# Moving the source one-hot construction of the edge-count phase from the Vector engine to the Scalar engine, with its new semaphore, batching and buffer alias

A Trainium2 kernel in raw Bass, reviewed for correctness before it was run.

## The reference

~~~python
import numpy as np
import jax
import jax.numpy as jnp
def _softmax(x, axis=-1):
    return jax.nn.softmax(x, axis=axis)
def _gelu(x):
    return jax.nn.gelu(x, approximate=True)
def _silu(x):
    return jax.nn.silu(x)
def _sigmoid(x):
    return jax.nn.sigmoid(x)
def _layernorm(x, axis=-1, eps=1e-05):
    m = jnp.mean(x, axis=axis, keepdims=True)
    v = jnp.var(x, axis=axis, keepdims=True)
    return (x - m) / jnp.sqrt(v + eps)
def _scatter_add(tgt, idx, src, axis=0):
    return tgt.at[idx].add(src)
def _segment_sum(src, seg, n):
    return jax.ops.segment_sum(src, seg, n)
kernel_name = 'mk_gps_d1_gnn_r8_a7daae'
def setup_inputs(seed: int=0):
    np.random.seed(seed)
    _w = jnp.asarray
    def _rec_inputs():
        import jax
        import jax.numpy as jnp
        _gk = jax.random.key(seed)
        x = -0.0001126 + 1 * jax.random.normal(jax.random.fold_in(_gk, 1), (1250, 768), jnp.float32)
        src = jax.random.randint(jax.random.fold_in(_gk, 2), (20000,), 0, 1250, jnp.int32)
        dst = jax.random.randint(jax.random.fold_in(_gk, 3), (20000,), 0, 1250, jnp.int32)
        _o = jnp.argsort(dst, stable=True)
        src = src[_o]
        dst = dst[_o]
        return (x, src, dst)
    x, src, dst = _rec_inputs()
    def _L0_gnn_setup():
        import jax, jax.numpy as jnp
        import numpy as np
        N = 1250
        E = 20000
        D = 768
        H1, C1 = (4, 192)
        H2, C2 = (2, 96)
        EPS = 1e-05
        NEG_SLOPE = 0.2
        def layer_norm(x, g, b):
            mu = x.mean(-1, keepdims=True)
            var = ((x - mu) ** 2).mean(-1, keepdims=True)
            return (x - mu) * jax.lax.rsqrt(var + EPS) * g + b
        def gat_conv(x, src, dst, W, a_src, a_dst, bias, H, C, n):
            h = (x @ W).reshape(n, H, C)
            s_src = (h * a_src).sum(-1)
            s_dst = (h * a_dst).sum(-1)
            e = jax.nn.leaky_relu(s_src[src] + s_dst[dst], NEG_SLOPE)
            emax = jax.ops.segment_max(e, dst, num_segments=n)
            ee = jnp.exp(e - emax[dst])
            denom = jax.ops.segment_sum(ee, dst, num_segments=n)
            alpha = ee / denom[dst]
            out = jax.ops.segment_sum(alpha[:, :, None] * h[src], dst, num_segments=n)
            return out.reshape(n, H * C) + bias
        key = jax.random.key(seed)
        ks = jax.random.split(key, 16)
        sd = 1.0 / np.sqrt(D)
        inp = {'x': jax.random.normal(ks[0], (N, D), jnp.float32), 'edge_index': jax.random.randint(ks[1], (2, E), 0, N, jnp.int64), 'norm_g': jnp.ones((D,), jnp.float32), 'norm_b': jnp.zeros((D,), jnp.float32), 'W1': jax.random.normal(ks[2], (D, H1 * C1), jnp.float32) * sd, 'a_src1': jax.random.normal(ks[3], (H1, C1), jnp.float32) * sd, 'a_dst1': jax.random.normal(ks[4], (H1, C1), jnp.float32) * sd, 'b1': jnp.zeros((H1 * C1,), jnp.float32), 'W2': jax.random.normal(ks[5], (H1 * C1, H2 * C2), jnp.float32) * sd, 'a_src2': jax.random.normal(ks[6], (H2, C2), jnp.float32) * sd, 'a_dst2': jax.random.normal(ks[7], (H2, C2), jnp.float32) * sd, 'b2': jnp.zeros((H2 * C2,), jnp.float32), 'Wu': jax.random.normal(ks[8], (D + H2 * C2, D), jnp.float32) / np.sqrt(D + H2 * C2), 'bu': jnp.zeros((D,), jnp.float32)}
        return inp
    _L0_gnn_all = _L0_gnn_setup()
    _L0_gnn_in = {k: v for k, v in _L0_gnn_all.items() if k in ('norm_g', 'norm_b', 'W1', 'a_src1', 'a_dst1', 'b1', 'W2', 'a_src2', 'a_dst2', 'b2', 'Wu', 'bu')}
    del _L0_gnn_all
    def _L0_mix_setup():
        import jax, jax.numpy as jnp
        import numpy as np
        NUM_HEADS = 12
        def _reference_tuple_inner(x, w_qkv, w_proj, b_proj):
            B, S, E = x.shape
            H = NUM_HEADS
            D = E // H
            qkv = (x @ w_qkv).reshape(B, S, 3, H, D).transpose(2, 0, 3, 1, 4)
            q, k, v = (qkv[0], qkv[1], qkv[2])
            q = jax.nn.elu(q) + 1.0
            k = jax.nn.elu(k) + 1.0
            kv = jnp.einsum('bhsd,bhse->bhde', k, v)
            k_sum = jnp.sum(k, axis=-2)
            z = 1.0 / jnp.einsum('bhsd,bhd->bhs', q, k_sum)
            out = jnp.einsum('bhsd,bhde->bhse', q, kv) * z[..., None]
            out = out.transpose(0, 2, 1, 3).reshape(B, S, E)
            out = out @ w_proj + b_proj
            return (out, kv)
        key = jax.random.key(seed)
        k1, k2, k3 = jax.random.split(key, 3)
        B, S, E = (8, 512, 768)
        x = jax.random.normal(k1, (B, S, E), dtype=jnp.float32)
        w_qkv = jax.random.normal(k2, (E, 3 * E), dtype=jnp.float32) * 0.02
        w_proj = jax.random.normal(k3, (E, E), dtype=jnp.float32) * 0.02
        b_proj = jnp.zeros((E,), dtype=jnp.float32)
        return {'x': x, 'w_qkv': w_qkv, 'w_proj': w_proj, 'b_proj': b_proj}
    _L0_mix_all = _L0_mix_setup()
    _L0_mix_in = {k: v for k, v in _L0_mix_all.items() if k in ('w_qkv', 'w_proj', 'b_proj')}
    del _L0_mix_all
    def _L0_ffn_setup():
        import jax, jax.numpy as jnp
        import numpy as np
        B, S, D = (4, 1024, 768)
        E = 8
        H = 768
        HS = 384
        TOPK_ROUTED = 2
        key = jax.random.key(seed)
        ks = jax.random.split(key, 10)
        w = lambda k, shape: jax.random.normal(k, shape, dtype=jnp.float32) * 0.02
        return {'x': jax.random.normal(ks[0], (B, S, D), dtype=jnp.float32), 'router_w': w(ks[1], (D, E)), 'w_gate': w(ks[2], (E, D, H)), 'w_up': w(ks[3], (E, D, H)), 'w_down': w(ks[4], (E, H, D)), 'ws_gate': w(ks[5], (D, HS)), 'ws_up': w(ks[6], (D, HS)), 'ws_down': w(ks[7], (HS, D)), 'sg_w': w(ks[8], (D, 1)), 'sg_b': jnp.zeros((1,), jnp.float32)}
    _L0_ffn_all = _L0_ffn_setup()
    _L0_ffn_in = {k: v for k, v in _L0_ffn_all.items() if k in ('router_w', 'w_gate', 'w_up', 'w_down', 'ws_gate', 'ws_up', 'ws_down', 'sg_w', 'sg_b')}
    del _L0_ffn_all
    return {'x': x, 'src': src, 'dst': dst, 'L0_gnn_norm_g': _L0_gnn_in['norm_g'], 'L0_gnn_norm_b': _L0_gnn_in['norm_b'], 'L0_gnn_W1': _L0_gnn_in['W1'], 'L0_gnn_a_src1': _L0_gnn_in['a_src1'], 'L0_gnn_a_dst1': _L0_gnn_in['a_dst1'], 'L0_gnn_b1': _L0_gnn_in['b1'], 'L0_gnn_W2': _L0_gnn_in['W2'], 'L0_gnn_a_src2': _L0_gnn_in['a_src2'], 'L0_gnn_a_dst2': _L0_gnn_in['a_dst2'], 'L0_gnn_b2': _L0_gnn_in['b2'], 'L0_gnn_Wu': _L0_gnn_in['Wu'], 'L0_gnn_bu': _L0_gnn_in['bu'], 'L0_mix_w_qkv': _L0_mix_in['w_qkv'], 'L0_mix_w_proj': _L0_mix_in['w_proj'], 'L0_mix_b_proj': _L0_mix_in['b_proj'], 'L0_ffn_router_w': _L0_ffn_in['router_w'], 'L0_ffn_w_gate': _L0_ffn_in['w_gate'], 'L0_ffn_w_up': _L0_ffn_in['w_up'], 'L0_ffn_w_down': _L0_ffn_in['w_down'], 'L0_ffn_ws_gate': _L0_ffn_in['ws_gate'], 'L0_ffn_ws_up': _L0_ffn_in['ws_up'], 'L0_ffn_ws_down': _L0_ffn_in['ws_down'], 'L0_ffn_sg_w': _L0_ffn_in['sg_w'], 'L0_ffn_sg_b': _L0_ffn_in['sg_b']}
def reference(x, src, dst, L0_gnn_norm_g, L0_gnn_norm_b, L0_gnn_W1, L0_gnn_a_src1, L0_gnn_a_dst1, L0_gnn_b1, L0_gnn_W2, L0_gnn_a_src2, L0_gnn_a_dst2, L0_gnn_b2, L0_gnn_Wu, L0_gnn_bu, L0_mix_w_qkv, L0_mix_w_proj, L0_mix_b_proj, L0_ffn_router_w, L0_ffn_w_gate, L0_ffn_w_up, L0_ffn_w_down, L0_ffn_ws_gate, L0_ffn_ws_up, L0_ffn_ws_down, L0_ffn_sg_w, L0_ffn_sg_b):
    import jax
    import jax.numpy as jnp
    def _L0_gnn_ref(x, edge_index, norm_g, norm_b, W1, a_src1, a_dst1, b1, W2, a_src2, a_dst2, b2, Wu, bu):
        import jax, jax.numpy as jnp
        import numpy as np
        N = 1250
        E = 20000
        D = 768
        H1, C1 = (4, 192)
        H2, C2 = (2, 96)
        EPS = 1e-05
        NEG_SLOPE = 0.2
        def layer_norm(x, g, b):
            mu = x.mean(-1, keepdims=True)
            var = ((x - mu) ** 2).mean(-1, keepdims=True)
            return (x - mu) * jax.lax.rsqrt(var + EPS) * g + b
        def gat_conv(x, src, dst, W, a_src, a_dst, bias, H, C, n):
            h = (x @ W).reshape(n, H, C)
            s_src = (h * a_src).sum(-1)
            s_dst = (h * a_dst).sum(-1)
            e = jax.nn.leaky_relu(s_src[src] + s_dst[dst], NEG_SLOPE)
            emax = jax.ops.segment_max(e, dst, num_segments=n)
            ee = jnp.exp(e - emax[dst])
            denom = jax.ops.segment_sum(ee, dst, num_segments=n)
            alpha = ee / denom[dst]
            out = jax.ops.segment_sum(alpha[:, :, None] * h[src], dst, num_segments=n)
            return out.reshape(n, H * C) + bias
        loops = jnp.arange(N, dtype=edge_index.dtype)
        src = jnp.concatenate([edge_index[0], loops])
        dst = jnp.concatenate([edge_index[1], loops])
        x_norm = layer_norm(x, norm_g, norm_b)
        out1 = gat_conv(x_norm, src, dst, W1, a_src1, a_dst1, b1, H1, C1, N)
        out2 = gat_conv(out1, src, dst, W2, a_src2, a_dst2, b2, H2, C2, N)
        combined = jnp.concatenate([x, out2], axis=-1)
        return combined @ Wu + bu
    def _L0_mix_ref(x, w_qkv, w_proj, b_proj):
        import jax, jax.numpy as jnp
        import numpy as np
        NUM_HEADS = 12
        def _reference_tuple_inner(x, w_qkv, w_proj, b_proj):
            B, S, E = x.shape
            H = NUM_HEADS
            D = E // H
            qkv = (x @ w_qkv).reshape(B, S, 3, H, D).transpose(2, 0, 3, 1, 4)
            q, k, v = (qkv[0], qkv[1], qkv[2])
            q = jax.nn.elu(q) + 1.0
            k = jax.nn.elu(k) + 1.0
            kv = jnp.einsum('bhsd,bhse->bhde', k, v)
            k_sum = jnp.sum(k, axis=-2)
            z = 1.0 / jnp.einsum('bhsd,bhd->bhs', q, k_sum)
            out = jnp.einsum('bhsd,bhde->bhse', q, kv) * z[..., None]
            out = out.transpose(0, 2, 1, 3).reshape(B, S, E)
            out = out @ w_proj + b_proj
            return (out, kv)
        return _reference_tuple_inner(x, w_qkv, w_proj, b_proj)[0]
    def _L0_ffn_ref(x, router_w, w_gate, w_up, w_down, ws_gate, ws_up, ws_down, sg_w, sg_b):
        import jax, jax.numpy as jnp
        import numpy as np
        B, S, D = (4, 1024, 768)
        E = 8
        H = 768
        HS = 384
        TOPK_ROUTED = 2
        probs = jax.nn.softmax(x @ router_w, axis=-1)
        gates, idx = jax.lax.top_k(probs, TOPK_ROUTED)
        gates = gates / jnp.sum(gates, axis=-1, keepdims=True)
        n_exp = router_w.shape[1]
        dense_g = jnp.sum(jax.nn.one_hot(idx, n_exp, dtype=x.dtype) * gates[..., None], axis=-2)
        g = jax.nn.silu(jnp.einsum('bsd,edh->bseh', x, w_gate))
        u = jnp.einsum('bsd,edh->bseh', x, w_up)
        expert_out = jnp.einsum('bseh,ehd->bsed', g * u, w_down)
        routed = jnp.einsum('bse,bsed->bsd', dense_g, expert_out)
        shared = jax.nn.silu(x @ ws_gate) * (x @ ws_up) @ ws_down
        alpha = jax.nn.sigmoid(x @ sg_w + sg_b)
        return alpha * shared + (1.0 - alpha) * routed
    edge_index = jnp.stack([src, dst])
    xn = _layernorm(x, axis=-1)
    x = x + _L0_gnn_ref(xn, edge_index, L0_gnn_norm_g, L0_gnn_norm_b, L0_gnn_W1, L0_gnn_a_src1, L0_gnn_a_dst1, L0_gnn_b1, L0_gnn_W2, L0_gnn_a_src2, L0_gnn_a_dst2, L0_gnn_b2, L0_gnn_Wu, L0_gnn_bu) + _L0_mix_ref(xn[None], L0_mix_w_qkv, L0_mix_w_proj, L0_mix_b_proj)[0]
    x = x + _L0_ffn_ref(_layernorm(x, axis=-1)[None], L0_ffn_router_w, L0_ffn_w_gate, L0_ffn_w_up, L0_ffn_w_down, L0_ffn_ws_gate, L0_ffn_ws_up, L0_ffn_ws_down, L0_ffn_sg_w, L0_ffn_sg_b)[0]
    return x
_drawn_inputs = setup_inputs
def setup_inputs(seed=0):
    import zlib
    import numpy as np
    out = dict(_drawn_inputs(seed))
    spreads = {'L0_gnn_norm_g': (1.0, 0.6),
     'L0_gnn_norm_b': (0.0, 0.1),
     'L0_gnn_b1': (0.0, 0.1),
     'L0_gnn_b2': (0.0, 0.1),
     'L0_gnn_bu': (0.0, 0.1),
     'L0_mix_b_proj': (0.0, 0.1)}
    factors = {'L0_gnn_a_src1': 4.553,
     'L0_gnn_a_dst1': 8.0,
     'L0_gnn_a_src2': 8.0,
     'L0_gnn_a_dst2': 8.0,
     'L0_mix_w_qkv': 8.0,
     'L0_mix_w_proj': 8.0,
     'L0_ffn_sg_w': 6.052}
    for name, (base, spread) in spreads.items():
        noise = np.random.default_rng([zlib.crc32(name.encode()), seed]).standard_normal(out[name].shape)
        drawn = base * np.exp(spread * noise) if base else spread * noise
        out[name] = jnp.asarray(drawn.astype(out[name].dtype))
    for name, factor in factors.items():
        out[name] = (out[name] * factor).astype(out[name].dtype)
    return out
~~~

## The kernel before

This version passed the check below.

Parts that the change does not touch are left out, as marked.

~~~python
from contextlib import ExitStack
import concourse.bass as bass
from concourse import mybir
F32 = mybir.dt.float32
BF16 = mybir.dt.bfloat16
F16 = mybir.dt.float16
I32 = mybir.dt.int32
U32 = mybir.dt.uint32
U16 = mybir.dt.uint16
ALU = mybir.AluOpType
ACT = mybir.ActivationFunctionType
AX = mybir.AxisListType
P = 128
EPS = 1e-5
SLOPE = 0.2
MASKED = -1.0e30
ARENA = 52900
SMALL = 3456
class Chain:
    def __init__(self, eng, sem):
        self.eng, self.sem, self.n = eng, sem, 0
    def __call__(self, ins):
# ... lines 23 to 28 left out
def gps_layer(nc, x, src, dst, norm_g, norm_b, W1, a_src1, a_dst1, b1, W2, a_src2, a_dst2, b2, Wu, bu,
              w_qkv, w_proj, b_proj, router_w, w_gate, w_up, w_down, ws_gate, ws_up, ws_down, sg_w, sg_b,
              out):
    N, D = x.shape
    KD = D // P
    NT = 10
    T = N // NT
    E = src.shape[0]
    EC = E // T
    H1, C1 = a_src1.shape
    H2, C2 = a_src2.shape
    NQ = D // C2
    VW = H2 * (C2 + 1) + 2 * H2
    DG = 3
    G = -(-N // DG)
    NBK = NT * DG
    CW = DG * G
    NCH = (E + NBK * (P - 1)) // P
    NCH += NCH % 2
    NE = router_w.shape[1]
    HS = ws_gate.shape[1]
    HP = P // 2
    NTM = -(-((2 * N + NE * (HP - 1)) // HP) // 2)
    assert T * NT == N and T * EC == E and T <= P and G <= 512 and NTM % 2 == 1
    assert C1 == 2 * C2 and H1 * C1 == D and NCH == 186
    with ExitStack() as ctx:
        def sem(name):
            return ctx.enter_context(nc.semaphore(name))
        arena = ctx.enter_context(nc.sbuf_tensor("arena", [P, ARENA], F32))
        ps = [ctx.enter_context(nc.psum_tensor(f"bank{i}", [P, 512], F32)) for i in range(8)]
# ... lines 59 to 110 left out
        def scratch(name, shape, dt):
            return nc.dram_tensor(name, shape, dt, kind="Internal").ap()
# ... lines 113 to 119 left out
        XA, XD = NT + XS0, NT - XS0
# ... lines 121 to 125 left out
        XS, KBUF = 20246, 15472
# ... lines 127 to 134 left out
        startrow = take(NBK, BF16)
        cmpb = take(NCH, BF16)
        xs = words(SMALL + XS, NT * D).rearrange("p (t d) -> p t d", t=NT)
        xnT = words(SMALL + XNT, KD * N).rearrange("p (k n) -> p k n", k=KD)
# ... lines 139 to 160 left out
        RC = 16
        RJ = EC // RC
        TC = 8
        NTB = 10
        NSC = EC - NTB * TC
        tab_at = 3040
        take = region(ZB + tab_at, 7600 - tab_at)
        ohlo = take(2 * TC * P, F16).rearrange("p (b c n) -> p b c n", b=2, c=TC)
        lov = take(2 * 2 * TC * P, F16).rearrange("p (b v c n) -> p b v c n", b=2, v=2, c=TC)
        ohhi = take(2 * TC * NCH, F16).rearrange("p (b c n) -> p b c n", b=2, c=TC)
        a2prod = words(SMALL + ZB + tab_at, NQ * 4 * C2).rearrange("p (q s h c) -> p q s h c", q=NQ, s=2, h=H2)
        take = region(ZB + 4608, 5536)
        bias_bc = take(H1 * VW)
        w1T = take(2 * 2 * D).rearrange("p (b f n) -> p b f n", b=2, f=2)
        rowsin = take(P)
        take = region(ZB, END - ZB)
        wq = take(KD * D).rearrange("p (k n) -> p k n", k=KD)
        QN = 2 * T
        NG = NT // 2
        qphi = take(2 * KD * QN).rearrange("p (b k n) -> p b k n", b=2, k=KD)
        qexp = take(2 * QN).rearrange("p (b n) -> p b n", b=2)
        qrelu = take(2 * QN).rearrange("p (b n) -> p b n", b=2)
        mixrow = take(2 * D).rearrange("p (b n) -> p b n", b=2)
        kvx = take(KD * 130).rearrange("p (k n) -> p k n", k=KD)
        OB = 6
        ohs = take(2 * OB * T, BF16).rearrange("p (b c n) -> p b c n", b=2, c=OB)
        ohd = take(4 * 418, BF16).rearrange("p (b n) -> p b n", b=4)
        a2bc = take(4 * C2)
        srow = take(NCH, F16)
        dcol = take(NCH)
        loh = take(EC, F16)
        hih = take(EC, F16)
        vhw = take(EC)
        vh = vhw.bitcast(F16).rearrange("p (c v) -> p v c", v=2)
        slot_i = take(NSC, I32)
        scattered = take(NCH)
        CW16 = NT * CW // 2 + 1
        counts_flat = words(SMALL + COUNTS, CW16, U16)[:, 0:NT * CW]
        counts = counts_flat.rearrange("p (t n) -> p t n", t=NT)
        mask = words(SMALL + MASK, NT * N // 2, BF16).rearrange("p (t n) -> p t n", t=NT)
        take = region(XNT, ZB - XNT)
        NPT = 3
        ptile = take(NPT * N).rearrange("p (b n) -> p b n", b=NPT)
        srowb = take(2 * N).rearrange("p (b n) -> p b n", b=2)
        junk = take(2 * N, BF16).rearrange("p (b n) -> p b n", b=2)
        take = region(ZB, END - ZB)
        NTB3 = 3
# ... lines 208 to 210 left out
        FW = 192
        NF = NT * D // FW
        wchunk = take(2 * KD * FW).rearrange("p (b k n) -> p b k n", b=2, k=KD)
        NX = 5
# ... lines 215 to 222 left out
        HG = HS + NE + 1
        KS = HS // P
# ... lines 225 to 233 left out
        WBO = END - 3 * KD * D
# ... lines 235 to 240 left out
        EWW = KD * D
        EW = [(SMALL + WBO + i * EWW, SMALL + w) for i, w in enumerate((0, EWW, V12 + NT * D + KD * N + KD * HG - EWW))]
# ... lines 243 to 277 left out
        NO = 4
# ... lines 279 to 296 left out
        block = ctx.enter_context(nc.Block())
        tp, dv, sc, pl = nc.tensor, nc.vector, nc.scalar, nc.gpsimd
        rowsplit = [(0, T // 5 * 5 - 5), (T - 5, 5)]
        def rows_dma(q, to, frm, s):
            for a, n in rowsplit:
                q.dma_start(to[a:a + n], frm[a:a + n]).then_inc(s, 16)
        s_const = sem("const_ready")
        s_rowz = sem("rows_cleared")
# ... lines 305 to 318 left out
        s_xta = sem("xT_copied_act")
        s_xtd = sem("xT_copied_dve")
        s_oh = sem("edge_onehot")
        s_tot = sem("edge_totals")
        s_totc = sem("edge_totals_copied")
        s_br = sem("edge_base_ready")
        s_cnt = sem("bucket_counts")
        s_chunks = sem("bucket_chunks")
        s_starts = sem("bucket_starts")
        s_startrow = sem("bucket_start_row")
        s_scat = sem("edges_scattered")
        s_scin = sem("scattered_edges_in")
        s_rank = sem("rank_psum")
        s_rankfree = sem("rank_taken")
        s_offs = sem("chunk_offsets")
        s_tb = sem("table_onehots")
        s_tbu = sem("table_onehots_used")
        s_tabin = sem("table_read")
        s_cz = sem("counts_cleared")
        s_diagc = sem("self_loops")
        s_kps = sem("k_psum")
        s_kexp = sem("k_exp")
        s_kfeat = sem("k_feature")
        s_vps = sem("v_psum")
        s_vsb = sem("v_sb")
        s_vones = sem("v_ones")
        s_kvused = sem("kv_used")
        s_kvx = sem("kv_blocks")
        s_w2a = sem("w2_columns")
        s_w1t = sem("w1T_psum")
        s_w1ta = sem("w1T_copied_act")
        s_w1td = sem("w1T_copied_dve")
        s_w12p = sem("w12_psum")
        s_w12a = sem("w12_copied_act")
        s_w12d = sem("w12_copied_dve")
        s_b1r = sem("b1_row")
        s_biasp = sem("bias_psum")
        s_bias = sem("bias_copied")
        s_w12s = sem("w12_scaled")
        s_h1p = sem("h1_psum")
        s_h1 = sem("h1_copied")
        s_s1 = sem("scores1_ready")
        s_qps = sem("q_psum")
        s_qexp = sem("q_exp")
        s_qfeat = sem("q_feature")
        s_mixps = sem("mix_psum")
        s_mixn = sem("mix_normalised")
        s_mixTp = sem("mixT_psum")
        s_mixT = sem("mixT_copied")
        s_ohb = sem("chunk_onehots")
        s_cps = sem("chunk_psum")
        s_acc = sem("chunk_counted")
        s_cf = sem("counts_as_float")
        s_mskT = sem("mask_psum")
        s_mask = sem("mask_ready")
        s_xrow = [sem(f"x_block_in{b}") for b in range(NX)]
        s_mst = [sem(f"mixed_block_out{b}") for b in range(NX)]
        s_f = sem("side_psum")
        s_fe = sem("side_taken")
        s_score = sem("scores2_ready")
        s_dst = sem("dst_rows")
        s_big = sem("largest_done")
        s_rowps = sem("row_psum")
        s_row = sem("row_copied")
        s_rowout = sem("rows_out")
        s_srow = [sem(f"score_row_in{b}") for b in range(2)]
        s_ab = sem("dst_rows_in")
        s_u = sem("head_u")
        s_t = sem("head_t")
        s_e = sem("head_exp")
        s_pt = sem("head_p")
        s_ptused = sem("head_p_used")
        s_hout = sem("head_out")
        s_o2p = sem("out2T_psum")
        s_o2 = sem("out2T_copied")
        s_o2ones = sem("out2T_ones")
        s_wub = sem("wub_in")
        s_fin = sem("gnn_psum")
        s_fin_taken = sem("gnn_taken")
        s_dve = sem("dve_step")
        s_pool = sem("pool_step")
        ROWSETS = [("s", 0, H1)] + [("ab", H1 + H2 + 2 * n, 2) for n in range(H1)] + [("s", H1, H2)] \
            + [("ab", H1 + H2 + 2 * n, 2) for n in range(H1, H1 + H2)]
        AB = [1, 2, 3, 4, 6, 7]
        S2 = 5
        PIECES = [(0, 4), (4, 4), (8, 2)]
        def side_mask(st):
            return 1 if 2 <= st < NT - 1 else 0
        SIDE_START1 = (0, 0, 11, 9)
        def side_layer1(h, st):
            return ((0, 1, 1, 1, 1, 1, 1, 1, 1, 0), (2, 1, 1, 1, 0, 0, 0, 0, 0, 0),
                    (2, 1, 1, 1, 1, 0, 0, 0, 0, 0), (2, 0, 0, 0, 0, 0, 0, 0, 0, 0))[h][st]
        SIDE_START2 = (3, 4, 11, 9)
        def side_layer2(h, st):
            return ((0, 1, 1, 1, 0, 0, 0, 0, 0, 0), (0,) * 10)[h][st]
        SIDE_END = 2
        AHEAD = 6
        def maxima(n, st):
            return ((0, 1, 2, 1, 2, 1, 1, 2, 1, 1), (1, 1, 1, 1, 1, 0, 1, 0, 0, 0), (1, 2, 1, 1, 1, 0, 0, 0, 0, 0),
                    (0,) * 10, (0, 1, 1, 1, 1, 0, 0, 0, 0, 0), (0,) * 10)[n][st]
        def rows_place(n):
            first = 0 if n < H1 else H1
            done = NT + AHEAD
            for m in range(first, n):
                for st in range(NT):
                    done += maxima(m, st)
                    if done >= (n - first + 1) * NT:
                        return m, st
            raise AssertionError(n)
        CHUNKS = [1, 2, 3, 0, 0, 1, 2, 3]
        NB = NF
        def mix_bank(t):
            return 6 if t == NT - 1 else 2
        def side_bank(u):
            n = sum(side_mask(st) for st in range(NT))
            return 6 + u % 2 if u < n else 5 + (u - n + 2) % 3
        assert sum(side_mask(s) for s in range(NT)) + sum(SIDE_START1) + sum(SIDE_START2) + SIDE_END + sum(
            side_layer1(h, s) for h in range(H1) for s in range(NT)) + sum(side_layer2(h, s) for h in range(H2) for s in range(NT)) == 2 * NF
# ... lines 437 to 697 left out
        def ffn_act(act):
# ... lines 699 to 702 left out
            act.wait_ge(s_stats, 3)
            sc.activation(std[0:T, 0:5], mv[0:T, 0:5, 1], ACT.Sqrt, bias=epst[0:T]).then_inc(s_std, 1)
            for t in range(3):
                take_xf(t)
            act.wait_ge(s_stats, 4)
            sc.activation(std[0:T, 5:NT], mv[0:T, 5:NT, 1], ACT.Sqrt, bias=epst[0:T]).then_inc(s_std, 1)
            for t in range(NT):
                if t + 3 < NT:
                    take_xf(t + 3)
                act.wait_ge(s_sgp, t + 1)
                sc.activation(sg_s[0:T, t], ps[t % 2][0:T, 0:HS], ACT.Silu).then_inc(s_ssil, 1)
            act.wait_ge(s_exin, 1)
            sc.activation(ex[0:T], ex[0:T], ACT.Exp)
            sc.activation(ex2[0:T], ex2[0:T], ACT.Exp).then_inc(s_exout, 1)
            act.wait_ge(s_sgb, 16)
            sc.activation(alpha[0:T], lg[0:T, :, NE], ACT.Sigmoid, bias=sgb[0:T]).then_inc(s_exout, 1)
            for t in range(NT):
                act.wait_ge(s_shT, t + 1)
                if t >= 2:
                    act.wait_ge(s_sdn, 2 * (t - 1))
                sc.activation(sg_hT[:, t % 2].rearrange("p k n -> p (k n)"), ps[4 + t % 2][:, 0:KS * T], ACT.Copy).then_inc(s_shTs, 1)
            def load_x(j, b):
                act.dma_start(xgb[:, b], xg_dram[bass.ds(j * P, P)]).then_inc(s_xg[b], 16)
# ... lines 726 to 730 left out
            def tile(j, b):
# ... lines 732 to 734 left out
                for i in range(2):
                    act.wait_ge(s_g, 2 * j + 2 + i)
                    sc.activation(gs[:, b, i * 384:(i + 1) * 384], ps[i][:, 0:384], ACT.Silu).then_inc(s_silu, 1)
                act.wait_ge(s_ht, 2 * j + 1)
                sc.activation(hT[:, b, 0:3].rearrange("p k n -> p (k n)"), ps[0][:, 0:384], ACT.Copy).then_inc(s_hTa, 1)
                if not last:
                    take_x(j + 1, 1 - b)
# ... lines 742 to 985 left out
        def _(sp):
# ... lines 987 to 995 left out
            for h in range(H2):
                sp.dma_start(w2x[0:C2, :, h * (C2 + 1):h * (C2 + 1) + C2],
                             W2[:, h * C2:(h + 1) * C2].rearrange("(q p) n -> p q n", p=C2)).then_inc(s_w1, 16)
            sp.dma_start(a2bc[0:C2, 0:2 * C2], a_src2.rearrange("h c -> (h c)").partition_broadcast(C2)).then_inc(s_w1, 16)
            sp.dma_start(a2bc[0:C2, 2 * C2:4 * C2], a_dst2.rearrange("h c -> (h c)").partition_broadcast(C2)).then_inc(s_w1, 16)
            sp.dma_start(xnT_dram, xnT.rearrange("p k n -> p (k n)")).then_inc(s_spill, 16)
            sp.wait_ge(s_const, 9)
            sp.dma_start(table_dram.rearrange("(p c) o -> p (c o)", p=P), zeros[:, 0:NCH]).then_inc(s_zero, 16)
            for j in range(NTM):
                sp.dma_start(xg_dram[j * P:(j + 1) * P], zeros).then_inc(s_zero, 16)
# ... lines 1006 to 1025 left out
            sp.wait_ge(s_mixps, NT)
            sp.wait_ge(s_acc, NCH)
            load_chunk(w_proj, 0)
            load_chunk(w_proj, 1)
# ... lines 1030 to 1060 left out
        def _(pool):
# ... lines 1062 to 1073 left out
            pl.tensor_copy(iota, iota_i).then_inc(s_const, 1)
            pl.tensor_copy(iota_h[:, 0:G], iota_i).then_inc(s_const, 1)
            pl.affine_select(out=tri, in_=tri, compare_op=ALU.is_ge, fill=0.0, base=-1,
                             pattern=[[1, P]], channel_multiplier=-1).then_inc(s_const, 1)
# ... lines 1078 to 1094 left out
        def _(pe):
            pe.wait_ge(s_const, 9)
            pe.wait_ge(s_cin, 96)
            tp.transpose(ps[7][:, 0:38], rowsin[0:38, :], ident[0:38, 0:38]).then_inc(s_colps, 1)
            pe.wait_ge(s_oh, 5)
            for b in range(NBK):
# ... lines 1101 to 1139 left out
            def chunk_buckets():
                pe.wait_ge(s_rankfree, RJ)
                tp.matmul(ps[6][0:1, 0:NCH], ones_b[0:NBK, 0:1], cmpb[0:NBK, 0:NCH], start=True, stop=True).then_inc(s_starts, 1)
            def table_products(i):
                if i == 0:
                    pe.wait_ge(s_rankfree, RJ)
                pe.wait_ge(s_tb, i + 1)
                for c in range(TC):
                    for v in range(2):
                        ins = tp.matmul(ps[7][:, v * NCH:(v + 1) * NCH], lov[0:T, i % 2, v, c, :], ohhi[0:T, i % 2, c, :],
                                        start=(i == 0 and c == 0 and v == 0), stop=(i == NTB - 1 and c == TC - 1 and v == 1),
                                        skip_group_check=True)
                ins.then_inc(s_tbu, 1)
            def edge_work(g):
                if g == 0:
                    edge_starts()
                if 1 <= g < 5:
                    for j in range(3 * (g - 1), min(3 * g, RJ)):
                        edge_rank(j)
                if g == 4:
# ... lines 1160 to 1187 left out
                    if t == 0:
                        pe.wait_ge(s_wb[1], 16)
                    else:
                        pe.wait_ge(s_vsb, 2 * (t - 1) + hf + 1)
                    for k in range(KD):
                        ins = tp.matmul(ps[2 + hf][0:T, 0:384], xnT[:, k, t * T:(t + 1) * T],
                                        wkv[:, 1, k, hf * 384:(hf + 1) * 384], start=(k == 0), stop=(k == KD - 1))
                    ins.then_inc(s_vps, 1)
                    edge_work(4 * t + 2 + hf)
                if t >= 1:
                    kv_accumulate(t - 1)
            kv_accumulate(NT - 1)
            counted = [0]
            def count_edges(n):
                for j in range(counted[0], min(counted[0] + n, NCH)):
                    if j == 0:
                        pe.wait_ge(s_offs, 1)
                    pe.wait_ge(s_ohb, j + 1)
                    if j >= 2:
                        pe.wait_ge(s_acc, j - 1)
                    tp.matmul(ps[6 + j % 2][0:T, 0:G], ohs[:, (j // OB) % 2, j % OB, :], ohd[:, j % 4, 0:G],
                              start=True, stop=True).then_inc(s_cps, 1)
                    counted[0] = j + 1
            def w1_turn(h, i):
                g = 4 * h + i
                if g >= 2:
                    pe.wait_ge((s_w1ta, s_w1td)[i % 2], (g - 2) // 2 + 1)
                else:
                    pe.wait_ge(s_w1, 80)
                    pe.wait_ge(s_kexp, 2 * NT)
                c = (2 * h + i // 2) * C2
                for b in range(3):
                    ins = tp.transpose(ps[i % 2][0:C2, b * P:(b + 1) * P], w1[:, 3 * (i % 2) + b, c:c + C2], ident)
                ins.then_inc(s_w1t, 1)
            def w12_product(h, kp):
                g = 3 * h + kp
                if g >= 2:
# ... lines 1225 to 1275 left out
            def attend(t):
                pe.wait_ge(s_qfeat, KD * (t // 2 + 1))
                if t == NT - 1:
                    pe.wait_ge(s_acc, NCH)
                elif t:
                    pe.wait_ge(s_mixn, 2 * t)
# ... lines 1282 to 1287 left out
            def turn_rows(i, col):
# ... lines 1289 to 1296 left out
                turned[0] = i + 1
                tp.transpose(ps[5][0:ROWSETS[i][2] * NT, 0:T], col, ident[0:T, 0:T]).then_inc(s_rowps, 1)
            def turn_mix(t):
                pe.wait_ge(s_mixn, 2 * t + 2)
# ... lines 1301 to 1336 left out
            def side_units(n):
                for _ in range(n):
# ... lines 1339 to 1342 left out
                    if u == 0:
                        pe.wait_ge(s_acc, NCH)
                        pe.wait_ge(s_mixT, 2 * NT)
                    if u == NF:
# ... lines 1347 to 1434 left out
            def xf_turn(t):
                pe.wait_ge(s_xf, t + 1)
                for hf in range(2):
                    if t:
                        pe.wait_ge((s_xta, s_xtd)[hf], (XA, XD)[hf] + t)
                    for i in range(3):
                        k = 3 * hf + i
                        ins = tp.transpose(ps[4 + hf][:, i * T:(i + 1) * T], xf[0:T, t, k * P:(k + 1) * P], ident[0:T, 0:T])
                    ins.then_inc(s_xt, 1)
            for t in range(7):
# ... lines 1445 to 1450 left out
        def _(act):
# ... lines 1452 to 1459 left out
            act.wait_ge(s_colps, 1)
            sc.activation(cols, ps[7][:, 0:38], ACT.Copy).then_inc(s_cols, 1)
            act.wait_ge(s_stats, 1)
            sc.activation(std[0:T], mv[0:T, :, 1], ACT.Sqrt, bias=epst[0:T]).then_inc(s_std, 1)
            for t in range(NT):
                for hf in range(2 if t < XS0 else 1):
                    q = 2 * t + hf
                    act.wait_ge(s_xt, q + 1)
                    sc.activation(xnT[:, 3 * hf:3 * hf + 3, t * T:(t + 1) * T],
                                  ps[q % 4][:, 0:3 * T].rearrange("p (k n) -> p k n", k=3), ACT.Copy).then_inc(s_xta, 1)
            act.wait_ge(s_stats, 2)
            sc.activation(std2[0:T], var2[0:T], ACT.Sqrt, bias=epst[0:T]).then_inc(s_std, 1)
            for t in range(NT):
                for hf in range(2):
                    act.wait_ge(s_kps, 2 * t + hf + 1)
                    if t:
                        act.wait_ge(s_kfeat, 2 * (t - 1) + hf + 1)
                    sc.activation(kexp[0:T, hf], ps[hf][0:T, 0:384], ACT.Exp)
                    sc.activation(krelu[0:T, hf], ps[hf][0:T, 0:384], ACT.Relu).then_inc(s_kexp, 1)
                for hf in range(2):
                    act.wait_ge(s_vps, 2 * t + hf + 1)
                    if t >= 2:
                        act.wait_ge(s_kvused, t - 1)
                    sc.activation(vbuf[0:T, t % 2, 3 * hf:3 * hf + 3, 0:P], ps[2 + hf][0:T, 0:384].rearrange("p (k n) -> p k n", k=3),
                                  ACT.Copy).then_inc(s_vsb, 1)
            def take_w1t(h, i):
                act.wait_ge(s_w1t, 4 * h + i + 1)
                if h >= 2:
                    act.wait_ge(s_w12p, 3 * (h - 1))
                sc.activation(w1T[0:C2, h % 2, i // 2, 0:384], ps[0][0:C2, 0:384], ACT.Copy).then_inc(s_w1ta, 1)
            act.wait_ge(s_tabin, 3)
            act.wait_ge(s_kvused, NT)
            take_w1t(0, 0)
            take_w1t(0, 2)
            for h in range(H1):
                for kp in range(3):
                    g = 3 * h + kp
                    if g % 2 == 0:
                        act.wait_ge(s_w12p, g + 1)
                        sc.activation(w12x[:, 2 * kp:2 * kp + 2, h, :], ps[2][:, 0:2 * VW].rearrange("p (k n) -> p k n", k=2),
                                      ACT.Copy).then_inc(s_w12a, 1)
                    if h + 1 < H1 and kp == 0:
                        take_w1t(h + 1, 0)
                    if h + 1 < H1 and kp == 1:
                        take_w1t(h + 1, 2)
            act.wait_ge(s_w12d, 6)
            for k in range(KD):
                act.wait_ge(s_biasp, k + 2)
                sc.activation(w12x[:, k], w12x[:, k], ACT.Copy, scale=gcol[:, k:k + 1]).then_inc(s_w12s, 1)
            def take_mixT(t):
                for hf in range(2):
                    act.wait_ge(s_mixTp, 2 * t + hf + 1)
                    sc.activation(mixT[:, 3 * hf:3 * hf + 3, t * T:(t + 1) * T],
                                  ps[4 + hf][:, 0:3 * T].rearrange("p (k n) -> p k n", k=3), ACT.Copy).then_inc(s_mixT, 1)
            def take_rows(i):
                kind, at, n = ROWSETS[i]
                act.wait_ge(s_rowps, i + 1)
                if i:
                    act.wait_ge(s_rowout, 16 * i)
                sc.activation(rowst[0:n * NT, 0:T], ps[5][0:n * NT, 0:T], ACT.Copy).then_inc(s_row, 1)
                act.wait_ge(s_row, i + 1)
                act.dma_start(rows_dram[at:at + n].rearrange("h (t p) -> (h t) p", t=NT), rowst[0:n * NT, 0:T]).then_inc(s_rowout, 16)
            def score_row(n):
                if n >= 2:
                    act.wait_ge(s_big, n - 1)
                act.wait_ge(s_rowout, 16 * (1 if n < H1 else S2 + 1))
                for a, m in rowsplit:
                    act.dma_start(srowb[a:a + m, n % 2], rows_dram[n].partition_broadcast(m)).then_inc(s_srow[n % 2], 16)
# ... lines 1528 to 1531 left out
                at = ROWSETS[AB[n]][1]
                for s in range(2):
                    for a, m in rowsplit:
                        act.dma_start(abbuf[a:a + m, n % 2, s], rows_dram[at + s].partition_broadcast(m)).then_inc(s_ab, 16)
                if n + 2 < H1:
                    score_row(n + 2)
            for g in range(NG):
                for mb in range(KD):
                    q = KD * g + mb
                    if q == 2:
                        take_rows(0)
                    act.wait_ge(s_qps, q + 1)
                    if q >= 2:
                        act.wait_ge(s_qfeat, q - 1)
                    sc.activation(qexp[:, q % 2], ps[q % 2][:, 0:QN], ACT.Exp)
                    sc.activation(qrelu[:, q % 2], ps[q % 2][:, 0:QN], ACT.Relu).then_inc(s_qexp, 1)
                    if g and mb % 3 == 2:
                        take_mixT(2 * (g - 1) + mb // 3)
            def count_floats(st):
                if st >= 2:
                    act.wait_ge(s_mskT, st - 1)
                sc.activation(tbuf[0:T, st % 2], counts[0:T, st, 0:N], ACT.Copy).then_inc(s_cf, 1)
            act.wait_ge(s_acc, NCH)
            act.wait_ge(s_diagc, NT)
            act.wait_ge(s_qps, KD * NG)
            count_floats(0)
            take_mixT(NT - 2)
            take_mixT(NT - 1)
            count_floats(1)
            act.wait_ge(s_mixps, NT)
            act.wait_ge(s_spill, 16)
            score_row(0)
            score_row(1)
            for st in range(2, NT):
                count_floats(st)
            def lower(n, st):
                j = n * NT + st
                if j >= NTB3:
                    act.wait_ge(s_pt, j - NTB3 + 1)
                if st == 0:
                    act.wait_ge(s_dst, n + 1)
                    act.wait_ge(s_ab, 64 * (n + 1))
                sc.activation(tbuf[0:T, j % NTB3], abbuf[0:T, n % 2, 0], ACT.Identity, bias=s02[0:T, n % 2, st:st + 1]).then_inc(s_u, 1)
            def heads(H, first, aside):
                take_rows(AB[first])
                send_rows(first)
                lower(first, 0)
                for n in range(first, first + H):
                    for st in range(NT):
# ... lines 1581 to 1584 left out
                        act.wait_ge(s_t, j + 1)
                        sc.activation(tbuf[0:T, j % NTB3], tbuf[0:T, j % NTB3], ACT.Exp).then_inc(s_e, 1)
                        aside(n - first, st)
                        for m in range(n + 1, first + H):
# ... lines 1589 to 1594 left out
            def take_out(h, i):
                a, m = PIECES[i]
                act.wait_ge(s_o2p, 3 * h + i + 1)
                sc.activation(out2T[0:C2, h, a * T:(a + m) * T], ps[4 if h == 0 else (0, 1, 4)[i]][0:C2, 0:m * T], ACT.Identity,
                              bias=b2col[0:C2, h:h + 1]).then_inc(s_o2, 1)
            def aside2(h, st):
                if h == 1 and 7 <= st < NT:
# ... lines 1602 to 1612 left out
        def _(dve):
# ... lines 1614 to 1649 left out
            for t in range(NT):
                if t % 2 == 0:
                    cs = slice(16 * t, 16 * t + 32)
                    dv.tensor_tensor(onehot[0:T, cs], iota[0:T, 0:NBK].unsqueeze(1).to_broadcast([T, 32, NBK]),
                                     dgf[0:T, cs].unsqueeze(2).to_broadcast([T, 32, NBK]), ALU.is_equal).then_inc(s_oh, 1)
                    dve.wait_ge(s_x[t // 2], 32)
                row_stats(xs, t)
# ... lines 1657 to 1688 left out
            def bucket_starts():
# ... lines 1690 to 1692 left out
                step.wait()
                dv.tensor_scalar(cmpb[0:NBK, 0:NCH], iota[0:NBK, 0:NCH], junk8[0:NBK, 0:1], None, ALU.is_ge).then_inc(s_startrow, 1)
            def edge_rank(j):
                dve.wait_ge(s_rank, j + 1)
# ... lines 1697 to 1702 left out
            def edge_slots():
# ... lines 1704 to 1713 left out
                dve.wait_ge(s_starts, 2)
                dv.tensor_scalar(offs_i[0:1], ps[6][0:1, 0:NCH], float(NBK - 1), float(G), ALU.min, ALU.mult).then_inc(s_offs, 1)
            def table_onehots(i):
                b = i % 2
# ... lines 1718 to 1721 left out
                step(dv.tensor_tensor(ohlo[0:T, b], iota_h[0:T, 0:P].unsqueeze(1).to_broadcast([T, TC, P]),
                                      loh[0:T, cs].unsqueeze(2).to_broadcast([T, TC, P]), ALU.is_equal))
                step(dv.tensor_tensor(ohhi[0:T, b], iota_h[0:T, 0:NCH].unsqueeze(1).to_broadcast([T, TC, NCH]),
                                      hih[0:T, cs].unsqueeze(2).to_broadcast([T, TC, NCH]), ALU.is_equal))
                step.wait()
                step(dv.tensor_tensor(lov[0:T, b, 0], ohlo[0:T, b], vh[0:T, 0, cs].unsqueeze(2).to_broadcast([T, TC, P]), ALU.mult))
                dv.tensor_tensor(lov[0:T, b, 1], ohlo[0:T, b], vh[0:T, 1, cs].unsqueeze(2).to_broadcast([T, TC, P]), ALU.mult)\
                    .then_inc(s_tb, 1)
            def w2_columns(i):
                if i == 0:
                    dve.wait_ge(s_w1, 80)
                    for s in range(2):
                        step(dv.tensor_tensor(a2prod[0:C2, :, s], w2x[0:C2, :, 0:2 * C2 + 2].rearrange("p q (h c) -> p q h c", h=H2)[:, :, :, 0:C2],
                                              a2bc[0:C2, 2 * C2 * s:2 * C2 * (s + 1)].rearrange("p (h c) -> p h c", h=H2).unsqueeze(1)
                                              .to_broadcast([C2, NQ, H2, C2]), ALU.mult))
                else:
# ... lines 1738 to 1745 left out
            def edge_work(g):
                if g == 0:
                    bucket_starts()
                if 1 <= g < 5:
                    for j in range(3 * (g - 1), min(3 * g, RJ)):
                        edge_rank(j)
                if g == 4:
                    edge_slots()
                    dv.memset(words(SMALL + COUNTS, CW16, I32)[0:T], 0).then_inc(s_cz, 1)
                if g in (5, 6):
                    w2_columns(g - 5)
# ... lines 1757 to 1763 left out
            for t in range(NT):
                for hf in range(2):
                    dve.wait_ge(s_kexp, 2 * t + hf + 1)
                    if t >= 2:
                        dve.wait_ge(s_kvused, t - 1)
                    stt(out=kbuf[0:T, t % 2, hf * 384:(hf + 1) * 384], in0=kexp[0:T, hf], scalar=1.0,
                        in1=krelu[0:T, hf], op0=ALU.min, op1=ALU.add).then_inc(s_kfeat, 1)
                    edge_work(4 * t + hf)
                edge_work(4 * t + 2)
                edge_work(4 * t + 3)
            dve.wait_ge(s_tbu, NTB)
            dve.wait_ge(s_scin, 16)
            rest = scattered.bitcast(F16).rearrange("p (c v) -> p v c", v=2)
            stt(out=srow, in0=ps[7][:, 0:NCH], scalar=-1.0, in1=rest[:, 0], op0=ALU.add, op1=ALU.add).then_inc(s_tabin, 1)
            stt(out=dcol, in0=ps[7][:, NCH:2 * NCH], scalar=-1.0, in1=rest[:, 1], op0=ALU.add, op1=ALU.add).then_inc(s_tabin, 1)
            dve.wait_ge(s_tabin, 3)
            dve.wait_ge(s_cz, 1)
            for t in range(NT):
                dv.tensor_copy(counts[0:T, t, t * T:(t + 1) * T], ident[0:T, 0:T]).then_inc(s_diagc, 1)
            dve.wait_ge(s_diagc, NT)
            counted = [0]
            def chunk_onehots(j):
                if j >= NCH:
                    return
                if j >= 4:
                    dve.wait_ge(s_cps, j - 3)
                if j % OB == 0:
                    step(dv.tensor_tensor(ohs[:, (j // OB) % 2], iota_h[:, 0:T].unsqueeze(1).to_broadcast([P, OB, T]),
                                          srow[:, j:j + OB].unsqueeze(2).to_broadcast([P, OB, T]), ALU.is_equal))
                dv.tensor_scalar(ohd[:, j % 4, 0:G], iota_h[:, 0:G], dcol[:, j:j + 1], None, ALU.is_equal)\
                    .then_inc(s_ohb, 1)
            def count_edges(n):
                for j in range(counted[0], min(counted[0] + n, NCH)):
                    off = dve.value_load(offs_i[0:1, j:j + 1], min_val=0, max_val=(NBK - 1) * G)
                    o = counts_flat[0:T, bass.ds(off, G)]
                    dve.wait_ge(s_cps, j + 1)
                    if j:
                        dve.wait_ge(s_acc, j)
                    dv.tensor_tensor(o, o, ps[6 + j % 2][0:T, 0:G], ALU.add).then_inc(s_acc, 1)
                    chunk_onehots(j + 2)
                    counted[0] = j + 1
            dve.wait_ge(s_offs, 1)
            chunk_onehots(0)
            chunk_onehots(1)
            def take_w1t(h, i):
                dve.wait_ge(s_w1t, 4 * h + i + 1)
                if h >= 2:
# ... lines 1811 to 1867 left out
            def query_feature(q):
# ... lines 1869 to 1872 left out
                stt(out=qphi[:, g % 2, mb], in0=qexp[:, q % 2], scalar=1.0, in1=qrelu[:, q % 2],
                    op0=ALU.min, op1=ALU.add).then_inc(s_qfeat, 1)
            for q in range(KD * NG):
                g, mb = q // KD, q % KD
# ... lines 1877 to 1906 left out
            for st in range(NT):
                dve.wait_ge(s_mskT, st + 1)
                for i, (a, n) in enumerate(PIECES):
                    dv.tensor_scalar(mask[0:T, a:a + n, st * T:(st + 1) * T],
                                     ps[(st % 2) * 3 + i][0:T, 0:n * T].rearrange("p (d m) -> p d m", d=n), 0.0, MASKED,
                                     ALU.is_equal, ALU.mult).then_inc(s_mask, 1)
                if st:
                    take_sides(side_mask(st - 1))
            take_sides(side_mask(NT - 1))
            dve.wait_ge(s_mask, 3 * NT)
            def heads(H, first, score, rows_out, late, start_units, sides):
# ... lines 1918 to 1936 left out
                def weigh(n, st):
# ... lines 1938 to 1941 left out
                    stt(out=ptile[0:T, j % NPT], in0=tbuf[0:T, j % NTB3], scalar=1.0, in1=counts[0:T, st, 0:N],
                        op0=ALU.min, op1=ALU.mult).then_inc(s_pt, 1)
                done = [0]
                def largest_next(k):
# ... lines 1946 to 2037 left out
_INS = ['x', 'src', 'dst', 'L0_gnn_norm_g', 'L0_gnn_norm_b', 'L0_gnn_W1', 'L0_gnn_a_src1', 'L0_gnn_a_dst1', 'L0_gnn_b1',
# ... lines 2039 to 2041 left out
_OUTS = [((1250, 768), 'float32')]
def kernel(**inputs):
# ... lines 2044 to 2049 left out
    for name in _INS:
        a = _np.ascontiguousarray(inputs[name])
        arrays[f"in_{name}_dram"] = a
        args.append(nc.dram_tensor(f"in_{name}_dram", a.shape, _mybir.dt.from_np(a.dtype), kind="ExternalInput").ap())
    for i, (shape, dtype) in enumerate(_OUTS):
        dt = _mybir.dt.from_np(_np.dtype(dtype))
        args.append(nc.dram_tensor(f"out_{i}_dram", shape, dt, kind="ExternalOutput").ap())
# ... lines 2057 to 2061 left out
~~~

## The change

The edge-count phase builds a source one-hot and a destination one-hot for each of 186 chunks, and both were made on the Vector engine, which is also the engine that accumulates the counts. The change gives the source one-hots to the Scalar engine as `relu(1 - |srow - iota|)`, with one Abs per chunk and one Relu per batch of three chunks. The calls are spread over the W1/W2 product, layer-1 projection and query phases, where that engine has spare time. The scratch for the absolute differences reuses `a2bc`, and the self-loop semaphore is folded into `s_cz` to free one for `s_ohs`.

~~~diff
--- before.py
+++ after.py
@@ -185,9 +185,10 @@
         OB = 6
         ohs = take(2 * OB * T, BF16).rearrange("p (b c n) -> p b c n", b=2, c=OB)
         ohd = take(4 * 418, BF16).rearrange("p (b n) -> p b n", b=4)
         a2bc = take(4 * C2)
-        srow = take(NCH, F16)
+        ohabs = a2bc.bitcast(BF16)[:, 0:OB * T].rearrange("p (c n) -> p c n", c=OB)
+        srow = take(NCH)
         dcol = take(NCH)
         loh = take(EC, F16)
         hih = take(EC, F16)
         vhw = take(EC)
@@ -333,10 +334,9 @@
         s_offs = sem("chunk_offsets")
         s_tb = sem("table_onehots")
         s_tbu = sem("table_onehots_used")
         s_tabin = sem("table_read")
-        s_cz = sem("counts_cleared")
-        s_diagc = sem("self_loops")
+        s_cz = sem("counts_cleared_and_self_loops")
         s_kps = sem("k_psum")
         s_kexp = sem("k_exp")
         s_kfeat = sem("k_feature")
         s_vps = sem("v_psum")
@@ -365,8 +365,9 @@
         s_mixn = sem("mix_normalised")
         s_mixTp = sem("mixT_psum")
         s_mixT = sem("mixT_copied")
         s_ohb = sem("chunk_onehots")
+        s_ohs = sem("source_onehots")
         s_cps = sem("chunk_psum")
         s_acc = sem("chunk_counted")
         s_cf = sem("counts_as_float")
         s_mskT = sem("mask_psum")
@@ -401,8 +402,10 @@
             + [("ab", H1 + H2 + 2 * n, 2) for n in range(H1, H1 + H2)]
         AB = [1, 2, 3, 4, 6, 7]
         S2 = 5
         PIECES = [(0, 4), (4, 4), (8, 2)]
+        def source_batch(j):
+            return j // 3 * 3, min(j // 3 * 3 + 3, NCH)
         def side_mask(st):
             return 1 if 2 <= st < NT - 1 else 0
         SIDE_START1 = (0, 0, 11, 9)
         def side_layer1(h, st):
@@ -1202,8 +1205,9 @@
                 for j in range(counted[0], min(counted[0] + n, NCH)):
                     if j == 0:
                         pe.wait_ge(s_offs, 1)
                     pe.wait_ge(s_ohb, j + 1)
+                    pe.wait_ge(s_ohs, 2 * source_batch(j)[1])
                     if j >= 2:
                         pe.wait_ge(s_acc, j - 1)
                     tp.matmul(ps[6 + j % 2][0:T, 0:G], ohs[:, (j // OB) % 2, j % OB, :], ohd[:, j % 4, 0:G],
                               start=True, stop=True).then_inc(s_cps, 1)
@@ -1486,12 +1490,33 @@
                 act.wait_ge(s_w1t, 4 * h + i + 1)
                 if h >= 2:
                     act.wait_ge(s_w12p, 3 * (h - 1))
                 sc.activation(w1T[0:C2, h % 2, i // 2, 0:384], ps[0][0:C2, 0:384], ACT.Copy).then_inc(s_w1ta, 1)
+            sources = [0]
+            batches = [0]
+            def source_onehots(n):
+                end = min(sources[0] + n, NCH)
+                while sources[0] < end:
+                    j = sources[0]
+                    j, to = source_batch(j)
+                    c, m = j % (2 * OB), to - j
+                    if to > OB:
+                        act.wait_ge(s_ohs, 2 * source_batch(to - OB - 1)[1])
+                    if to > 2 * OB:
+                        act.wait_ge(s_cps, to - 2 * OB)
+                    for i in range(m):
+                        sc.activation(ohabs[:, c % OB + i], iota_h[:, 0:T], ACT.Abs, bias=srow[:, j + i:j + i + 1], scale=-1.0)\
+                            .then_inc(s_ohs, 1)
+                    act.wait_ge(s_ohs, 2 * j + m)
+                    sc.activation(ohs.rearrange("p b c n -> p (b c n)")[:, c * T:(c + m) * T],
+                                  ohabs.rearrange("p c n -> p (c n)")[:, c % OB * T:(c % OB + m) * T], ACT.Relu, bias=1.0, scale=-1.0)\
+                        .then_inc(s_ohs, m)
+                    sources[0] = to
             act.wait_ge(s_tabin, 3)
             act.wait_ge(s_kvused, NT)
             take_w1t(0, 0)
             take_w1t(0, 2)
+            source_onehots(6)
             for h in range(H1):
                 for kp in range(3):
                     g = 3 * h + kp
                     if g % 2 == 0:
@@ -1501,12 +1526,15 @@
                     if h + 1 < H1 and kp == 0:
                         take_w1t(h + 1, 0)
                     if h + 1 < H1 and kp == 1:
                         take_w1t(h + 1, 2)
+                    source_onehots(2)
             act.wait_ge(s_w12d, 6)
             for k in range(KD):
                 act.wait_ge(s_biasp, k + 2)
                 sc.activation(w12x[:, k], w12x[:, k], ACT.Copy, scale=gcol[:, k:k + 1]).then_inc(s_w12s, 1)
+            for q in range(2 * NT):
+                source_onehots(4)
             def take_mixT(t):
                 for hf in range(2):
                     act.wait_ge(s_mixTp, 2 * t + hf + 1)
                     sc.activation(mixT[:, 3 * hf:3 * hf + 3, t * T:(t + 1) * T],
@@ -1546,14 +1574,15 @@
                     sc.activation(qexp[:, q % 2], ps[q % 2][:, 0:QN], ACT.Exp)
                     sc.activation(qrelu[:, q % 2], ps[q % 2][:, 0:QN], ACT.Relu).then_inc(s_qexp, 1)
                     if g and mb % 3 == 2:
                         take_mixT(2 * (g - 1) + mb // 3)
+                    source_onehots(3)
             def count_floats(st):
                 if st >= 2:
                     act.wait_ge(s_mskT, st - 1)
                 sc.activation(tbuf[0:T, st % 2], counts[0:T, st, 0:N], ACT.Copy).then_inc(s_cf, 1)
             act.wait_ge(s_acc, NCH)
-            act.wait_ge(s_diagc, NT)
+            act.wait_ge(s_cz, NT + 1)
             act.wait_ge(s_qps, KD * NG)
             count_floats(0)
             take_mixT(NT - 2)
             take_mixT(NT - 1)
@@ -1778,19 +1807,16 @@
             stt(out=dcol, in0=ps[7][:, NCH:2 * NCH], scalar=-1.0, in1=rest[:, 1], op0=ALU.add, op1=ALU.add).then_inc(s_tabin, 1)
             dve.wait_ge(s_tabin, 3)
             dve.wait_ge(s_cz, 1)
             for t in range(NT):
-                dv.tensor_copy(counts[0:T, t, t * T:(t + 1) * T], ident[0:T, 0:T]).then_inc(s_diagc, 1)
-            dve.wait_ge(s_diagc, NT)
+                dv.tensor_copy(counts[0:T, t, t * T:(t + 1) * T], ident[0:T, 0:T]).then_inc(s_cz, 1)
+            dve.wait_ge(s_cz, NT + 1)
             counted = [0]
             def chunk_onehots(j):
                 if j >= NCH:
                     return
                 if j >= 4:
                     dve.wait_ge(s_cps, j - 3)
-                if j % OB == 0:
-                    step(dv.tensor_tensor(ohs[:, (j // OB) % 2], iota_h[:, 0:T].unsqueeze(1).to_broadcast([P, OB, T]),
-                                          srow[:, j:j + OB].unsqueeze(2).to_broadcast([P, OB, T]), ALU.is_equal))
                 dv.tensor_scalar(ohd[:, j % 4, 0:G], iota_h[:, 0:G], dcol[:, j:j + 1], None, ALU.is_equal)\
                     .then_inc(s_ohb, 1)
             def count_edges(n):
                 for j in range(counted[0], min(counted[0] + n, NCH)):
~~~

## The check

The check is the build for the chip, then a run in the instruction-level simulator with its race detector on. The run must end, and the outputs must be finite and agree with the reference within bounds. The ways it can end:

A. it passes
B. a data race: two accesses to the same memory (SBUF, PSUM or DRAM) that nothing orders, a PSUM bank conflict among them
C. a semaphore race: a wait that different increments can meet, or an increment or clear that is not ordered with a wait and can change what the wait sees
D. deadlock or hang: instructions wait on each other for ever, whether the build finds the cycle, the simulator stops, or the run times out
E. NaN or inf turns up in an output or on the way
F. wrong values: finite, but they differ from the reference by more than the check allows
G. a read of memory that was never written or still holds another tile's data, or an access out of bounds
H. the build refuses the kernel: no space, an operand or instruction that the hardware rules do not allow, or a check of the builder such as low-precision accumulation
I. the chip stops the program with an error

## The review, before the run

**Values.** `srow` holds integers, now in F32 so that it can serve as a bias pointer. `|srow - iota|` is exact in bf16 up to 256, and anything at or above 1 gives 0 after `Relu(1 - x)`. An unused slot at -1 gives distance at least 1, so the one-hot is exact.

**ohs layout.** 186 = 62 × 3, so m is always 3 and c is 0, 3, 6 or 9. The flat slice `c*T:(c+m)*T` matches PE's `ohs[:, (j // OB) % 2, j % OB, :]`.

**ohabs.** It needs 750 bf16 = 375 words of the 384 in `a2bc`. The Vector engine's read of `a2bc` in `w2_columns` comes before its last two `s_tabin` increments, and ACT waits `s_tabin` 3.
- RAW: `wait_ge(s_ohs, 2 * j + m)` equals every increment issued so far.
- WAR: for batch j the wait is 2(j-3), which is the Relu of batch j-6. That batch is the previous user of the half.

**ohs reuse.** `wait_ge(s_cps, to - 2 * OB)` covers chunks up to j-10, the last readers of those three slots. PE waits 2·to, which is reached only by that batch's Relu because ACT completes in order.

**s_cz.** One memset plus 10 copies, all from the Vector engine, against waits of 1 and 11. This is safe.

**Space.** `srow` grows by 93 words. END and ZB are not shown, so an overflow of the region cannot be excluded.

**Builder.** `then_inc(s_ohs, m)` adds 3 on a compute instruction, where every other visible compute increment is 1. `bias=1.0` is given as a float. Both are probably accepted.

**Pacing (least trusted).** `source_onehots(n)` runs whole batches while `sources[0] < end`, and `end` is taken from the already overshot `sources[0]`. A call with 2 therefore always makes 3, and a call with 4 always makes 6. The excess accumulates:
- 6 at the start;
- 12 calls with 2 bring it to 42, not 30;
- 20 calls with 4 bring it to 162, not 110;
- then 3 per query step.

Each batch past 12 blocks ACT until `s_cps >= to - 12`. The W12 loop step `it` needs 3·it - 3 chunks multiplied. That is 24 at step 9, 27 at step 10 and 30 at step 11. Before its first query Exp, ACT needs 150.

The `count_edges(n)` calls on PE and the Vector engine are not shown. The ACT arguments look like a mirror of them: 2 × 12 + 4 × 20 = 104, and the remaining 82 over 30 query steps needs 3 per step. `attend(NT - 1)` still has to wait `s_acc` NCH, which also says counting runs deep into the query phase.

Under that schedule PE has multiplied 24 chunks when the W12 loop ends. ACT then sits at step 10 waiting for `s_cps` 27. It has not reached `sc.activation(w12x[:, k], ..., scale=gcol...)`, so `s_w12s` stays 0. The layer-1 product needs the scaled `w12x`, so PE stops there, and its next `count_edges` lies behind that product. Neither engine moves again. One extra call of 4 ahead of that wait gives 28, still short of 30.

Even past that point, the second place closes the same way. ACT demands 150 chunks before any query Exp. PE has about 104 to 110 before a third query group needs banks 0 and 1 drained by ACT.

Only a PE schedule of about 3 and 6 per step would clear both thresholds. It would leave 1 per query step, which fits poorly with the 3 on ACT.

Chances: A 26%, B 4%, C 4%, D 55%, E 1%, F 2%, G 1%, H 6%, I 1%.

Forecast: D

## The result

The version deadlocked.

~~~text
DeadlockException: Deadlock detected!
simulate(): machine quiescent with 17 timeline(s) still parked — deadlock:
  core 0 I-106: parked on SemWait { wait: SyncWait { sync_type: semaphore, id: 162, ant_name: Some("q_psum"), wait_mode: sem_ge_imm, wait_value: Some(30), wait_reg: None }, receive_overhead_ns: 0 }
  core 0 I-1178: parked on SemWait { wait: SyncWait { sync_type: semaphore, id: 190, ant_name: Some("largest_done"), wait_mode: sem_ge_imm, wait_value: Some(6), wait_reg: None }, receive_overhead_ns: 35 }
  core 0 I-1181: parked on DeviceAcquire { device: Engine { engine: Pool, component: WAIT_STAGE }, role: OTHER, parts: DeviceParts { mask: 65535, mode: 0 } }
  core 0 I-2742: parked on DeviceAcquire { device: Engine { engine: PE, component: WAIT_STAGE }, role: OTHER, parts: DeviceParts { mask: 65535, mode: 0 } }
  core 0 I-2742: parked on SemWait { wait: SyncWait { sync_type: semaphore, id: 158, ant_name: Some("w12_scaled"), wait_mode: sem_ge_imm, wait_value: Some(1), wait_reg: None }, receive_overhead_ns: 29 }
  core 0 I-2744: parked on DeviceAcquire { device: Engine { engine: PE, component: WAIT_STAGE }, role: OTHER, parts: DeviceParts { mask: 65535, mode: 0 } }
  core 0 I-2747: parked on DeviceAcquire { device: Engine { engine: PE, component: WAIT_STAGE }, role: OTHER, parts: DeviceParts { mask: 65535, mode: 0 } }
  core 0 I-6899: parked on SemWait { wait: SyncWait { sync_type: semaphore, id: 171, ant_name: Some("chunk_psum"), wait_mode: sem_ge_imm, wait_value: Some(27), wait_reg: None }, receive_overhead_ns: 8 }
  core 0 I-6900: parked on DeviceAcquire { device: Engine { engine: Activation, component: WAIT_STAGE }, role: OTHER, parts: DeviceParts { mask: 65535, mode: 0 } }
  core 0 I-6901: parked on DeviceAcquire { device: Engine { engine: Activation, component: WAIT_STAGE }, role: OTHER, parts: DeviceParts { mask: 65535, mode: 0 } }
  core 0 I-6902: parked on DeviceAcquire { device: Engine { engine: Activation, component: WAIT_STAGE }, role: OTHER, parts: DeviceParts { mask: 65535, mode: 0 } }
  core 0 I-8864: parked on SemWait { wait: SyncWait { sync_type: semaphore, id: 171, ant_name: Some("chunk_psum"), wait_mode: sem_ge_imm, wait_value: Some(25), wait_reg: None }, receive_overhead_ns: 11 }
  Core 0: PE waits for ACT, ACT waits for PE.
  The program has branches, so an instruction said to be still to come may never run.
[cut]
~~~

## The repair

A later version passed the same check. Against the failing version:

~~~diff
--- before.py
+++ after.py
@@ -1486,24 +1486,23 @@
                         act.wait_ge(s_kvused, t - 1)
                     sc.activation(vbuf[0:T, t % 2, 3 * hf:3 * hf + 3, 0:P], ps[2 + hf][0:T, 0:384].rearrange("p (k n) -> p k n", k=3),
                                   ACT.Copy).then_inc(s_vsb, 1)
             def take_w1t(h, i):
                 act.wait_ge(s_w1t, 4 * h + i + 1)
                 if h >= 2:
                     act.wait_ge(s_w12p, 3 * (h - 1))
                 sc.activation(w1T[0:C2, h % 2, i // 2, 0:384], ps[0][0:C2, 0:384], ACT.Copy).then_inc(s_w1ta, 1)
             sources = [0]
-            batches = [0]
+            asked = [0]
             def source_onehots(n):
-                end = min(sources[0] + n, NCH)
-                while sources[0] < end:
-                    j = sources[0]
-                    j, to = source_batch(j)
+                asked[0] = min(asked[0] + n, NCH)
+                while sources[0] < NCH and source_batch(sources[0])[1] <= asked[0]:
+                    j, to = source_batch(sources[0])
                     c, m = j % (2 * OB), to - j
                     if to > OB:
                         act.wait_ge(s_ohs, 2 * source_batch(to - OB - 1)[1])
                     if to > 2 * OB:
                         act.wait_ge(s_cps, to - 2 * OB)
                     for i in range(m):
                         sc.activation(ohabs[:, c % OB + i], iota_h[:, 0:T], ACT.Abs, bias=srow[:, j + i:j + i + 1], scale=-1.0)\
                             .then_inc(s_ohs, 1)
                     act.wait_ge(s_ohs, 2 * j + m)
~~~

## Why

The fault is in how `source_onehots(n)` counts. It sets `end = min(sources[0] + n, NCH)` and then issues whole batches of three while `sources[0] < end`. `sources[0]` has already overshot from the call before, so the overshoot is never paid back. In this kernel every call with 2 issues 3 chunks, and every call with 4 issues 6.

The arithmetic runs as follows.
- `source_onehots(6)` issues chunks 0 to 5.
- Each of the twelve `source_onehots(2)` calls in the `h`, `kp` loop then issues one batch. After call k the batch ends at `to` = 6 + 3k.
- From `to` > 12 on, ACT runs `act.wait_ge(s_cps, to - 2 * OB)` before the batch's Abs, which is a wait for 3k - 6.
- Call 10 waits for 24. Call 11, the trip h = 3, kp = 1, has `to` = 39 and waits for 27.

The tool shows this value: I-6899 waits for `chunk_psum` 27, and its neighbours I-6900 to I-6902 are held in Activation's wait stage.

The other side stands at 24. I-8864 waits for `chunk_psum` 25. ACT's waits in `source_onehots` are multiples of 3, so this is not one of them. It fits the Vector engine's `dve.wait_ge(s_cps, j + 1)` at j = 24, reached once the wait for 24 had been met. PE is parked on `w12_scaled` 1.

The order in code is this.
- ACT: call 11 of `source_onehots(2)` comes first, then call 12, then the loop `sc.activation(w12x[:, k], ...)` that raises `s_w12s`.
- PE: the products of chunks 0 to 23 come first, then the wait for `s_w12s` 1, then the product of chunk 24. The calls of PE's `count_edges` are left out above. That the wait precedes chunk 24 follows from PE being parked there with `s_cps` at 24.

So ACT waits for chunk products that lie behind PE's wait, and PE waits for a scaling that lies behind ACT's wait. The tool says the same: "PE waits for ACT, ACT waits for PE."

PE is not short of one-hots. ACT had issued the batches up to chunk 35, so `s_ohs` can reach 72, while chunk 24 needs 54. The wait on `s_cps` for reuse of the slots is itself correct; ACT reaches it too early.

The repair accumulates the requests in `asked[0]` and issues a batch only when `source_batch(sources[0])[1] <= asked[0]`. ACT may now lag the requests by up to two chunks but never runs ahead of them. After all twelve calls `asked[0]` is 30, the last batch ends at 30, and its wait is for 18, below the 24 that PE had supplied. After the twenty calls with 4 it is 110, with a last wait for 96. The thirty calls with 3 bring it to the cap of 186, and since 186 is a multiple of 3 every batch is issued.

No wait is removed or weakened, so this cures the cycle and does not merely silence the check. The later version passed. Replacing the unused `batches` list has no effect of its own, and merging the two `j, to` lines changes nothing.

The `s_cz` merge, the F32 `srow` and the `ohabs` alias are left untouched by the repair, and the later version passed with them, so they are not the cause. The waits on `q_psum` 30 and `largest_done` 6 belong to later phases and look like bystanders.

Not settled: whether a second stall would have followed. With the overshoot, ACT would have demanded `s_cps` 150 before the first query Exp (not run).

## On a chip

A chip would most likely hang as well (not run there). The cycle follows from program order on two engines and not from timing: the Trainium skill's architecture page says that each engine runs its own stream and synchronises only through semaphores, and its page on debugging hangs names unsatisfiable semaphore waits as a cause, reported as a timeout or as status 1204.

## The review in hindsight

The forecast D and its mechanism were right. The deciding step was to take `source_onehots` as code that carries state between calls: "`end` is taken from the already overshot `sources[0]`". That was followed by running the totals against `to - 12`.

The review named the step, ACT at zero-based step 10, the wait for 27, PE's 24 products, and `s_w12s` staying at 0. The tool shows ACT's wait for 27 and PE parked on `w12_scaled` 1, so that semaphore was still 0; the step and the 24 follow from the wait values 27 and 25 and the code.

PE's `count_edges` calls are left out above. The review inferred 2 per step from ACT's own arguments, 2, 4 and 3, and the totals they give. The run bears out the 24.

The claim of a second stall at 150 chunks was never reached by the run and stays open.

## What to carry to other kernels

When work asked for in small amounts is issued in whole batches, check whether the rounding is paid back at the next call: sum what is issued, not what is asked for, over every trip. Then hold that sum against what the partner engine has produced at the same point in its own code, above all before each wait for buffer reuse. A correct reuse wait becomes half of a deadlock if the engine reaches it before issuing something its partner must have before it can meet that wait. Keeping a running total of requests and issuing only what fits under it removed the cycle here.
